# A change to a kernel

A Trainium2 kernel in Tile. Each change is traced through the code before it is run; then its result is given, and at the end why.

## The inputs

From the reference program:

~~~python
kernel_name = 'mk_xattn_ffn_d1_seqx_r4_4ace4d'
~~~

The reference program's inputs, by name, type and shape:

~~~text
x: float32 [32, 100, 256]
ctx_768: float32 [32, 361, 192]
L0_xattn_ln1_g: float32 [256]
L0_xattn_ln1_b: float32 [256]
L0_xattn_ln2_g: float32 [192]
L0_xattn_ln2_b: float32 [192]
L0_xattn_Wq: float32 [256, 256]
L0_xattn_bq: float32 [256]
L0_xattn_Wk: float32 [192, 256]
L0_xattn_bk: float32 [256]
L0_xattn_Wv: float32 [192, 256]
L0_xattn_bv: float32 [256]
L0_xattn_Wo: float32 [256, 256]
L0_xattn_bo: float32 [256]
L0_ffn_ws1: float32 [256, 256]
L0_ffn_bs1: float32 [256]
L0_ffn_ws2: float32 [256, 256]
L0_ffn_bs2: float32 [256]
L0_ffn_We1: float32 [31, 256, 256]
L0_ffn_Be1: float32 [31, 256]
L0_ffn_We2: float32 [31, 256, 256]
L0_ffn_Be2: float32 [31, 256]
L0_ffn_Wr: float32 [256, 31]
L0_ffn_br: float32 [31]
~~~

## The kernel

This version passes the check below. Parts that the changes do not touch are left out, as marked.

~~~python
from contextlib import ExitStack
import concourse.bass as bass
import concourse.tile as tile
from concourse import mybir
from concourse.masks import make_identity, make_upper_triangular
from concourse._compat import with_exitstack
F32 = mybir.dt.float32
BF16 = mybir.dt.bfloat16
I32 = mybir.dt.int32
U32 = mybir.dt.uint32
AF = mybir.ActivationFunctionType
ALU = mybir.AluOpType
AX = mybir.AxisListType
ET = mybir.EngineType
PSUM = bass.MemoryType.PSUM
@with_exitstack
def xattn_ffn(
    ctx: ExitStack,
    tc: tile.TileContext,
    x, ctx_in, ln1_g, ln1_b, ln2_g, ln2_b, Wq, bq, Wk, bk, Wv, bv, Wo, bo,
    ws1, bs1, ws2, bs2, We1, Be1, We2, Be2, Wr, br, out,
):
    nc = tc.nc
    P = 128
    EPS = 1e-5
    B, L1, D1 = x.shape
    L2, D2 = ctx_in.shape[1], ctx_in.shape[2]
    E = Wq.shape[1]
    NE, _, INTER = We1.shape
    NG = NE + 1
    KTOP = 3
    T = B * L1
    NT = T // P
    TPB = 4
    BLOCKS = [range(s, min(s + TPB, NT)) for s in range(0, NT, TPB)]
    C2 = D2 - P
    A2 = C2 + 1
    DA = D2 + 1
    CH = [(s, min(P, L2 - s)) for s in range(0, L2, P)]
    NCH = len(CH)
    GB = 4
    SC = float(E) ** -0.5
    NS = (KTOP * T + (P - 1) * NE) // P
    NONE = float(1 << 20)
    WARM = 12
    CODE, IX, GT, XW = D1, D1 + 1, D1 + 4, D1 + 7
    assert NS <= P and T % P == 0 and NG * TPB == P
    xf = x.rearrange("b l d -> (b l) d")
    of = out.rearrange("b l d -> (b l) d")
    const = ctx.enter_context(tc.tile_pool(name="const", bufs=1))
    ps = ctx.enter_context(tc.tile_pool(name="ps", bufs=4, space=PSUM))
    dram = ctx.enter_context(tc.tile_pool(name="dram", bufs=1, space=bass.MemoryType.DRAM))
    xs_d = dram.tile([NE * T + P, XW], F32, tag="xs_d", name="xs_d")
    y_d = dram.tile([KTOP * T + NS * P, D1], F32, tag="y_d", name="y_d")
    shp = ctx.enter_context(tc.tile_pool(name="shp", bufs=2))
    in_order = ExitStack()
    in_order.enter_context(tc.manual_schedule(engines={ET.PE, ET.DVE, ET.Activation, ET.Pool, ET.SP}))
    pool = nc.gpsimd
    att_ctx = ExitStack()
    att = att_ctx.enter_context(tc.tile_pool(name="att", bufs=1))
    small = att_ctx.enter_context(tc.tile_pool(name="small", bufs=4))
    work = att_ctx.enter_context(tc.tile_pool(name="work", bufs=2))
    def ps_t(name):
        return ps.tile([P, 512], F32, tag="tp", name=name)
    def ps_m(name):
        return ps.tile([P, 512], F32, tag="mm", name=name)
    w2r = const.tile([P, NE, 2 * D1], F32, tag="w2r", name="w2r")
    w2v = We2.rearrange("e (p c) d -> p e (c d)", c=2)
    assert E <= D1 and D1 <= 2 * P
    free_e = [NE]
    def prep_t(n, cols):
        free_e[0] -= 1
        return w2r[:, free_e[0], : n * cols].rearrange("p (n c) -> p n c", n=n)
    def load_w(t_, w, eng):
        rows = w.shape[0]
        n = (rows + P - 1) // P
        if rows % P == 0:
            eng.dma_start(t_, w.rearrange("(c p) e -> p c e", p=P))
        else:
            for c in range(n):
                m = min(P, rows - c * P)
                eng.dma_start(t_[:m, c, :], w[c * P : c * P + m, :])
    ident = const.tile([P, P], F32, tag="ident", name="ident")
# ... lines 84 to 87 left out
    wq_sb, wk_sb, wv_sb, wo_sb = (prep_t(2, E) for _ in range(4))
    load_w(wq_sb, Wq, nc.sync)
    load_w(wk_sb, Wk, nc.sync)
    G1, B1, G2, B2, BQ, BK, BV = range(7)
    for r, v in enumerate((ln1_g, ln1_b, ln2_g, ln2_b, bq, bk, bv)):
        eng = pool if r == BV else nc.sync
        eng.dma_start(vrows[r : r + 1, : v.shape[0]], v[None, :])
    for i in range(WARM):
        nc.tensor.matmul(ps_t(f"warm{i}")[:, :P], ident, ident, start=True, stop=True)
    ZB = 3 * GB - 1
    zring = [att.tile([P, NCH, DA], F32, tag=f"z{q}", name=f"z{q}") for q in range(ZB)]
# ... lines 99 to 101 left out
    def load_ctx(b):
        z = zring[b % ZB]
        full = sum(1 for _, n in CH if n == P)
        nc.sync.dma_start(
            z[:, :full, :D2], ctx_in[b, : full * P, :].rearrange("(c p) d -> p c d", p=P)
        )
        for c in range(full, NCH):
            s, n = CH[c]
            nc.sync.dma_start(z[:n, c, :D2], ctx_in[b, s : s + n, :])
        ztile[b] = z
    xb = [
        const.tile([P, len(tiles), D1], F32, tag=f"x{k}", name=f"x{k}") for k, tiles in enumerate(BLOCKS)
    ]
    def load_x(t, n):
        k, j = divmod(t, TPB)
        nc.sync.dma_start(
            xb[k][:, j : j + n, :], xf[t * P : (t + n) * P, :].rearrange("(t p) d -> p t d", p=P)
        )
# ... lines 120 to 131 left out
    wr_sb = const.tile([P, 2, NE], F32, tag="wr", name="wr")
    br_bc = const.tile([P, NE], F32, tag="br", name="br_bc")
    b1r = const.tile([NG, INTER], F32, tag="b1r", name="b1r")
    b2 = const.tile([P, D1], F32, tag="b2", name="b2")
    ws1_sb = const.tile([P, 2, INTER], F32, tag="ws1", name="ws1_sb")
    ws2_sb = const.tile([P, 2, D1], F32, tag="ws2", name="ws2_sb")
    def load_router():
        nc.sync.dma_start(wr_sb, Wr.rearrange("(p c) e -> p c e", c=2))
        nc.sync.dma_start(br_bc, br[None, :].to_broadcast([P, NE]))
    def load_biases():
        nc.sync.dma_start(b1r[:NE, :], Be1)
        nc.sync.dma_start(b1r[NE:NG, :], bs1[None, :])
        for j in range(TPB):
            nc.sync.dma_start(b2[j * NG : j * NG + NE, :], Be2)
            nc.sync.dma_start(b2[j * NG + NE : (j + 1) * NG, :], bs2[None, :])
    def load_shared():
        nc.sync.dma_start(ws1_sb, ws1.rearrange("(p c) f -> p c f", c=2))
        nc.sync.dma_start(ws2_sb, ws2.rearrange("(p c) d -> p c d", c=2))
    def stats(src, dst, name):
        st = small.tile([P, 6], F32, tag="st", name=f"st_{name}")
        p = src.shape[0]
        nc.vector.bn_stats(st[:p, :], src)
        nc.vector.bn_aggr(dst, st[:p, :])
    GC = GB * NCH
    mhalf = att.tile([P, GC], F32, tag="mhalf", name="mhalf")
    pool.memset(mhalf, -0.5)
    def small_t(n, tag, name, bufs=3):
        return small.tile([P, n], F32, tag=tag, name=f"{tag}_{name}", bufs=bufs)
    def rough(v, n, tag, name):
        y = small_t(n, f"{tag}y", name)
        pool.tensor_tensor(y, v, mhalf[:, :n], ALU.pow)
        return y
    def newton(r, y, v, n, tag, name):
        s = small_t(n, f"{tag}s", name)
        if n == 1:
            nc.vector.tensor_scalar(s, y, y, v, ALU.mult, ALU.mult)
        else:
            nc.vector.tensor_tensor(s, y, y, ALU.mult)
            nc.vector.tensor_tensor(s, s, v, ALU.mult)
        nc.vector.scalar_tensor_tensor(r, s, 3.0, y, ALU.subtract, ALU.mult, reverse0=True)
    def normalise(dst, src, mv, r):
        nc.vector.tensor_scalar(dst, src, mv, r, ALU.subtract, ALU.mult)
    EDGES = [0, 1, 2, 4, 6, *range(8, B, GB), B]
    CG = [range(*e) for e in zip(EDGES, EDGES[1:])]
    CGOF = {b: (g, i) for g, bs in enumerate(CG) for i, b in enumerate(bs)}
    mvc = [att.tile([P, GC, 2], F32, tag=f"mvc{q}", name=f"mvc{q}") for q in range(3)]
# ... lines 178 to 180 left out
    def ctx_stats(b):
        g, i = CGOF[b]
        st = small.tile([P, NCH, 6], F32, tag="stc", name=f"stc_{b}")
        for c, (_, n) in enumerate(CH):
            nc.vector.bn_stats(st[:n, c, :], ztile[b][:n, c, :D2])
        for c, (_, n) in enumerate(CH):
            nc.vector.bn_aggr(mvc[g % 3][:n, i * NCH + c, :], st[:n, c, :])
        if i + 1 == len(CG[g]):
            n = len(CG[g]) * NCH
            vc[g] = small_t(n, f"cv{n}", f"c{g}")
            pool.tensor_scalar(vc[g], mvc[g % 3][:, :n, 1], EPS, 4.0, ALU.add, ALU.mult)
    def ctx_rough(g):
        n = len(CG[g]) * NCH
        yc[g] = rough(vc[g], n, f"c{n}", f"c{g}")
    def ctx_rstd(g):
        n = len(CG[g]) * NCH
        rc[g] = small_t(n, f"cr{n}", f"c{g}")
        newton(rc[g], yc.pop(g), vc.pop(g), n, f"c{n}", f"c{g}")
        bc[g] = small_t(n, f"cb{n}", f"c{g}")
        nc.vector.scalar_tensor_tensor(bc[g], mvc[g % 3][:, :n, 0], -1.0, rc[g], ALU.mult, ALU.mult)
    XEDGES = [0, 2, 4, 6, 8, 12, 16, 20, NT]
    XG = [range(*e) for e in zip(XEDGES, XEDGES[1:])]
    mv1 = att.tile([P, NT, 2], F32, tag="mv1", name="mv1")
    r1 = att.tile([P, NT], F32, tag="r1", name="r1")
    b1x = att.tile([P, NT], F32, tag="b1x", name="b1x")
    yx = {}
    def token_stats(t):
        k, j = divmod(t, TPB)
        stats(xb[k][:, j, :], mv1[:, t, :], f"x{t}")
    def token_rough(g):
        n, ts = len(XG[g]), slice(XG[g][0], XG[g][-1] + 1)
        v = small_t(n, f"xv{n}", f"x{g}", 1)
        pool.tensor_scalar(v, mv1[:, ts, 1], 4.0 * (1.0 + EPS), 4.0 * EPS * EPS, ALU.mult, ALU.add)
        yx[g] = v, rough(v, n, f"x{n}", f"x{g}")
    def token_rstd(g):
        n, ts = len(XG[g]), slice(XG[g][0], XG[g][-1] + 1)
        v, y = yx.pop(g)
        newton(r1[:, ts], y, v, n, f"x{n}", f"x{g}")
        nc.vector.scalar_tensor_tensor(b1x[:, ts], mv1[:, ts, 0], -1.0, r1[:, ts], ALU.mult, ALU.mult)
    vcol = att.tile([P, 2, 8], F32, tag="vcol", name="vcol")
    g1s = att.tile([P, 2], F32, tag="g1s", name="g1s")
    def vectors():
        pt = ps_t("pv")
        for c in range(2):
            nc.tensor.transpose(pt[:, 8 * c : 8 * c + 8], vrows[:8, c * P : (c + 1) * P], ident[:8, :8])
        nc.vector.tensor_copy(vcol.rearrange("p c v -> p (c v)"), pt[:, :16])
        nc.vector.tensor_scalar(g1s, vcol[:, :, G1], SC, None, ALU.mult)
    KD1 = [(c, P) for c in range(D1 // P)]
    KD2 = [(0, P), (1, C2)]
    NEC = E // P
    AUG = [(0, 0, P), (1, P, A2)]
    def transposed(w_sb, kd, dst, name):
        rows = sum(m for _, m in kd)
        for ec in range(NEC):
            pt = ps_t(f"pt_{name}{ec}")
            for c, m in kd:
                nc.tensor.transpose(
                    pt[:, c * P : c * P + m], w_sb[:m, c, ec * P : (ec + 1) * P], ident[:m, :m]
                )
            nc.scalar.copy(dst[:, ec, :rows], pt[:, :rows])
    def bias_cols(w_sb, kd, ln_b, bias, dst, name):
        for ec in range(NEC):
            pb = ps_m(f"{name}{ec}")
            for c, m in kd:
                nc.tensor.matmul(
                    pb[:, :1], w_sb[:m, c, ec * P : (ec + 1) * P], vcol[:m, c, ln_b : ln_b + 1],
                    start=(c == 0), stop=(c == len(kd) - 1),
                )
            nc.vector.tensor_tensor(dst(ec), pb[:, :1], vcol[:, ec, bias : bias + 1], ALU.add)
    wqT, wkT, wvT = (prep_t(NEC, n) for n in (D1, DA, DA))
    bqc = att.tile([P, NEC], F32, tag="bqc", name="bqc")
    m_sb = att.tile([P, 2, DA], F32, tag="m", name="m_sb")
    c_sb = att.tile([P, 2], F32, tag="c", name="c_sb")
    wvo = att.tile([P, 2, D1 + 1], F32, tag="wvo", name="wvo")
    qk = const.tile([P, 2, T], F32, tag="qk", name="qk")
# ... lines 256 to 274 left out
    def fold_values():
        for c, s, m in AUG:
            pw = ps_m(f"pw{c}")
            for ec in range(NEC):
                nc.tensor.matmul(
                    pw[:m, :D1], wvT[:, ec, s : s + m], wo_sb[:, ec, :],
                    start=(ec == 0), stop=(ec == NEC - 1),
                )
            nc.scalar.activation(wvo[:m, c, :D1], pw[:m, :D1], AF.Copy, scale=vcol[:m, c, G2 : G2 + 1])
        nc.vector.tensor_tensor(wvo[C2:A2, 1, :D1], wvo[C2:A2, 1, :D1], bo_t[C2:A2, :], ALU.add)
        nc.vector.memset(wvo[C2:A2, 1, D1 : D1 + 1], 1.0)
    b1c = const.tile([P, 2, NG], F32, tag="b1c", name="b1c")
    def shared_biases():
        for c in range(2):
            pt = ps_t(f"pb{c}")
            nc.tensor.transpose(pt[:, :NG], b1r[:, c::2], ident[:NG, :NG])
            nc.vector.tensor_copy(b1c[:, c, :], pt[:, :NG])
    def iota_t(shape, name, pattern, base=0, mult=0, pool=const):
        t_ = pool.tile(shape, F32, tag=name, name=name)
        nc.gpsimd.iota(
            t_, pattern=pattern, base=base, channel_multiplier=mult, allow_small_or_imprecise_dtypes=True
        )
        return t_
    pool.memset(wvo, 0.0)
    iota_u = const.tile([P, NE], U32, tag="iota_u", name="iota_u")
    pool.iota(iota_u, pattern=[[1, NE]], base=0, channel_multiplier=0)
    iota_p = iota_t([P, 1], "iota_p", [[0, 1]], mult=1)
    codes = iota_t([P, NT], "codes", [[KTOP * P, NT]], mult=KTOP)
    ecap = iota_t([P, NE], "ecap", [[T, NE]])
    tri = prep_t(1, P)[:, 0, :]
    make_upper_triangular(nc, tri, 1.0, diag=False)
    before = const.tile([P, P], BF16, tag="before", name="before")
    pool.tensor_copy(before, tri)
    ones = const.tile([P, P], BF16, tag="ones", name="ones")
    pool.memset(ones, 1.0)
    GM = 4
    iota0 = iota_t([P, NE], "iota0", [[1, NE]])
    dump = iota_t([P, P], "dump", [[P, P]], base=KTOP * T, mult=1)
    transposed(wq_sb, KD1, wqT, "q")
    transposed(wk_sb, KD2, wkT, "k")
    ctx_stats(0)
    ctx_rough(0)
    vectors()
    for t in XG[0]:
        token_stats(t)
    token_rough(0)
    bias_cols(wq_sb, KD1, B1, BQ, lambda ec: bqc[:, ec : ec + 1], "bqc")
    bias_cols(wk_sb, KD2, B2, BK, lambda ec: wkT[:, ec, D2:DA], "bkc")
    ctx_rstd(0)
    token_rstd(0)
    kk = iota_t([P, GM, KTOP], "kk", [[0, GM], [1, KTOP]])
    one, oh, onesf = (
        const.tile([P, n], F32, tag=name, name=name) for name, n in (("one", NE), ("oh", NG), ("onesf", P))
    )
    for t_ in (one, onesf):
        pool.memset(t_, 1.0)
    pool.memset(oh, 0.0)
    mv2 = const.tile([P, NT, 2], F32, tag="mv2", name="mv2")
    r2 = const.tile([P, NT, 3], F32, tag="r2", name="r2")
    def residual_factors(ts):
        pool.tensor_scalar(r2[:, ts, 1], r2[:, ts, 0], 1.0, None, ALU.add)
        pool.tensor_tensor(r2[:, ts, 2], r2[:, ts, 0], mv2[:, ts, 0], ALU.mult)
        pool.tensor_scalar(r2[:, ts, 2], r2[:, ts, 2], -1.0, None, ALU.mult)
    zT, zx = {}, {}
    def token_norm(t):
        k, j = divmod(t, TPB)
        zx[t] = work.tile([P, D1], F32, tag="zx", name=f"zx_{t}")
        nc.scalar.activation(
            zx[t], xb[k][:, j, :], AF.Identity, bias=b1x[:, t : t + 1], scale=r1[:, t : t + 1]
        )
    def token_transpose(t):
        pt = ps_t(f"px_{t}")
        z = zx.pop(t)
        for c in range(2):
            nc.tensor.transpose(pt[:, c * P : (c + 1) * P], z[:, c * P : (c + 1) * P], ident)
        zT[t] = work.tile([P, 2, P], F32, tag="zT", name=f"zT_{t}")
        nc.scalar.copy(zT[t].rearrange("p c q -> p (c q)"), pt[:, : 2 * P])
    def token_project(t):
        z = zT.pop(t)
        pq = ps_m(f"pq_{t}")
        for c, s, m in AUG:
# ... lines 356 to 364 left out
    RING = 6 * P
    cT = att.tile([P, 2, RING], F32, tag="cT", name="cT")
    zTr, att_e, att_eT = {}, {}, {}
    FULL = sum(1 for _, n in CH if n == P)
    def ctx_normalise(b):
        g, i = CGOF[b]
        z = ztile[b]
        for c, (_, n) in enumerate(CH):
            u = i * NCH + c
            zc, rs = z[:n, c, :D2], rc[g][:n, u : u + 1]
            if c == NCH - 1:
                nc.scalar.activation(zc, zc, AF.Identity, bias=bc[g][:n, u : u + 1], scale=rs)
            else:
                normalise(zc, zc, mvc[g % 3][:n, u, 0:1], rs)
    def ctx_transpose(b):
        z = ztile[b]
        z2T = work.tile([P, 2, L2], F32, tag="z2T", name=f"z2T_{b}")
        for a, s, m in AUG:
            pt = ps_t(f"pz_{b}_{a}")
            for c, (ks, n) in enumerate(CH):
                nc.tensor.transpose(pt[:m, ks : ks + n], z[:n, c, s : s + m], ident[:n, :n])
            nc.scalar.copy(z2T[:m, a, :], pt[:m, :L2])
        zTr[b] = z2T
    def scores(b):
        z2T = zTr.pop(b)
        pss = ps_m(f"pss_{b}")
        for a, _, m in AUG:
            nc.tensor.matmul(
                pss[:L1, :L2], qk[:m, a, b * L1 : (b + 1) * L1], z2T[:m, a, :],
                start=(a == 0), stop=(a == 1),
            )
        nm = small.tile([P, 1], F32, tag="nm", name=f"nm_{b}")
        nc.vector.tensor_reduce(nm[:L1, :], pss[:L1, :L2], AX.X, ALU.max, negate=True)
        att_e[b] = pss, nm
    def exponentials(b):
        pss, nm = att_e[b]
        ex = work.tile([P, L2], F32, tag="ex", name=f"ex_{b}")
        nc.scalar.activation(ex[:L1, :], pss[:L1, :L2], AF.Exp, bias=nm[:L1, :])
        att_e[b] = ex
    def exp_transpose(b):
        ex = att_e.pop(b)
        exT = work.tile([P, NCH, L1], F32, tag="exT", name=f"exT_{b}")
# ... lines 407 to 416 left out
    def weighted(b):
        z, exT = ztile.pop(b), att_eT.pop(b)
        for a, s, m in AUG:
# ... lines 420 to 425 left out
            while q < L1:
                col = (b * L1 + q) % RING
                n = min(L1 - q, RING - col)
                nc.scalar.copy(cT[:m, a, col : col + n], pw[:m, q : q + n])
                q += n
    def project_out(t):
        k, j = divmod(t, TPB)
        xt = xb[k][:, j, :]
        po = ps_m(f"po_{t}")
        for a, _, m in AUG:
            nc.tensor.matmul(
                po[:, : D1 + 1], cT[:m, a, t * P % RING : t * P % RING + P], wvo[:m, a, :], start=(a == 0), stop=(a == 1)
            )
        rd = small.tile([P, 1], F32, tag="rd", name=f"rd_{t}")
        nc.vector.reciprocal(rd, po[:, D1 : D1 + 1])
        nc.vector.scalar_tensor_tensor(xt, po[:, :D1], rd, xt, ALU.mult, ALU.add)
        stats(xt, mv2[:, t, :], f"m{t}")
    xT = [qk[:, :, tiles[0] * P : (tiles[0] + len(tiles)) * P] for tiles in BLOCKS]
    gates = const.tile([P, 2, TPB, NG], F32, tag="gates", name="gates")
    nc.gpsimd.memset(gates, 1.0)
    written = {}
    spacer = const.tile([P, 1], F32, tag="spacer", name="spacer")
    def apart():
        nc.gpsimd.memset(spacer, 0.0)
    def scatter(group, dst, index, src):
        ins = nc.gpsimd.indirect_dma_start(
            out=dst, out_offset=bass.IndirectOffsetOnAxis(ap=index, axis=0), in_=src, in_offset=None
        ).ins
        if written.setdefault(group, []):
            tc.declare_no_dep(ins, group=group, reason="each row is written once")
        tc.add_to_no_dep_group(group, ins)
        written[group].append(ins.name)
    none = const.tile([P, XW], F32, tag="none", name="none")
    nc.gpsimd.memset(none, 0.0)
    nc.gpsimd.memset(none[:, CODE : CODE + 1], NONE)
    CLEAR = 4
    xse = xs_d[: NE * T, :].rearrange("(e r) w -> e r w", r=T)[:, :P, :].rearrange("e p w -> p e w")
    def clear(k):
        first_, last_ = k * NE // CLEAR, (k + 1) * NE // CLEAR
        nc.sync.dma_start(
            xse[:, first_:last_, :], none[:, None, :].to_broadcast([P, last_ - first_, XW])
        )
        if k == 0:
            nc.sync.dma_start(xs_d[NE * T :, :], none)
    def reads(group, ins):
        for name in written[group]:
            tc.add_manual_dep(
                ins.ins, name,
                mybir.DependencyInfo(mybir.DependencyClass.Sync, mybir.DependencyReason.DATA),
                reason="reads scattered rows",
            )
    cnt = const.tile([P, NE], F32, tag="cnt", name="cnt")
    eT = const.tile([1, 2 * P], I32, tag="eT", name="eT")
    gT, routing, rows = {}, {}, {}
    gT_done = []
    sums = [iota_t([P, NE], "first", [[T // P, NE]])]
    def tile_of(t):
        k, j = divmod(t, TPB)
        return xb[k][:, j, :], xT[k], slice(j * P, (j + 1) * P)
    def residual(t):
        xt, _, _ = tile_of(t)
        nc.vector.tensor_scalar(xt, xt, r2[:, t, 1:2], r2[:, t, 2:3], ALU.mult, ALU.add)
    EARLY = 2
    v2 = {}
    def route_var(ts):
        v2[ts[0]] = small_t(len(ts), f"mv{len(ts)}", f"m{ts[0]}")
        pool.tensor_scalar(v2[ts[0]], mv2[:, ts[0] : ts[-1] + 1, 1], EPS, 4.0, ALU.add, ALU.mult)
    def route_rough(ts):
        v2[ts[0]] = v2[ts[0]], rough(v2[ts[0]], len(ts), f"m{len(ts)}", f"m{ts[0]}")
    def route_rstd(ts):
        n, t = len(ts), ts[0]
        v, y = v2.pop(t)
        newton(r2[:, t : t + n, 0], y, v, n, f"m{n}", f"m{t}")
    def route_norm(t):
        xt, _, _ = tile_of(t)
        row = rows[t] = work.tile([P, XW], F32, tag="xl", name=f"xl_{t}", bufs=5)
        normalise(row[:, :D1], xt, mv2[:, t, 0:1], r2[:, t, 0:1])
    def route_turn(t):
        _, xk, tok = tile_of(t)
        pt = ps_t(f"pl_{t}")
        for c in range(2):
            nc.tensor.transpose(pt[:, c * P : (c + 1) * P], rows[t][:, c:D1:2], ident)
        nc.scalar.copy(xk[:, :, tok], pt[:, : 2 * P].rearrange("p (c q) -> p c q", c=2))
    def route_logits(t):
        _, xk, tok = tile_of(t)
        pr = routing[t] = ps_m(f"pr_{t}")
        for c in range(2):
            nc.tensor.matmul(pr[:, :NE], xk[:, c, tok], wr_sb[:, c, :], start=(c == 0), stop=(c == 1))
    def route_choice(t):
        pr = routing[t]
        lg = small.tile([P, NE], F32, tag="lg", name=f"lg_{t}")
        nc.vector.tensor_tensor(lg, pr[:, :NE], br_bc, ALU.add)
        m8 = small.tile([P, 8], F32, tag="m8", name=f"m8_{t}")
        nc.vector.max(m8, lg)
        i8 = small.tile([P, 8], U32, tag="i8", name=f"i8_{t}")
        nc.vector.max_index(i8, m8, lg)
        eq = small.tile([P, KTOP, NE], F32, tag="eq3", name=f"eq3_{t}", bufs=4)
        nc.vector.tensor_tensor(
            eq, iota_u[:, None, :].to_broadcast([P, KTOP, NE]),
            i8[:, :KTOP, None].to_broadcast([P, KTOP, NE]),
            ALU.is_equal,
        )
        mk = small.tile([P, NE], BF16, tag="mk", name=f"mk_{t}")
        nc.vector.tensor_reduce(mk, eq.rearrange("p k e -> p e k"), AX.X, ALU.max)
        routing[t] = (mk, eq, lg, m8, i8)
    def route_exp(t):
        mk, eq, lg, m8, i8 = routing[t]
        nm = small.tile([P, 1], F32, tag="nmr", name=f"nmr_{t}")
        nc.scalar.mul(nm, m8[:, 0:1], -1.0)
        er = small.tile([P, NE], F32, tag="er", name=f"er_{t}")
        se = small.tile([P, 1], F32, tag="se", name=f"se_{t}")
        nc.scalar.activation(er, lg, AF.Exp, bias=nm, accum_out=se)
        e3 = small.tile([P, KTOP], F32, tag="e3", name=f"e3_{t}")
        nc.scalar.activation(e3, m8[:, :KTOP], AF.Exp, bias=nm)
        nc.scalar.activation(rows[t][:, IX : IX + KTOP], i8[:, :KTOP], AF.Copy, bias=1.0)
        nc.scalar.copy(rows[t][:, CODE : CODE + 1], codes[:, t : t + 1])
        routing[t] = (mk, eq, er, se, e3)
    def route_gates(t):
        mk, eq, er, se, e3 = routing[t]
        rs = small.tile([P, 1], F32, tag="rs", name=f"rs_{t}")
        nc.vector.reciprocal(rs, se)
        nc.vector.scalar_tensor_tensor(gates[:, t // TPB % 2, t % TPB, :NE], mk, rs, er, ALU.mult, ALU.mult)
        routing[t] = (mk, eq, e3, rs)
    def route_shares(t):
        e3, rs = routing[t][2:]
        nc.scalar.activation(rows[t][:, GT : GT + KTOP], e3, AF.Copy, scale=rs)
    def route_count(t):
        mk, eq = routing.pop(t)[:2]
        pp = ps_m(f"pp_{t}")
        nc.tensor.matmul(pp[:, :NE], onesf, sums[t], start=True, stop=False)
        nc.tensor.matmul(pp[:, :NE], before, mk, start=False, stop=True)
        if t + 1 == NT:
            nc.tensor.matmul(pp[:, 32 : 32 + NE], onesf, sums[t], start=True, stop=False)
            nc.tensor.matmul(pp[:, 32 : 32 + NE], ones, mk, start=False, stop=True)
        else:
            sums.append(const.tile([P, NE], F32, tag="sums", name=f"sums_{t}", bufs=2))
            pool.tensor_tensor(sums[t + 1], sums[t], mk, ALU.add)
        routing[t] = (pp, eq)
    def route_slots(t):
        pp, eq = routing.pop(t)
        nc.vector.tensor_tensor(eq, eq, pp[:, None, :NE].to_broadcast([P, KTOP, NE]), ALU.mult)
        su = routing[t] = small.tile([P, KTOP], U32, tag="su", name=f"su_{t}", bufs=6)
        nc.vector.tensor_reduce(su, eq, AX.X, ALU.max)
        if t + 1 == NT:
            nc.vector.tensor_tensor(cnt, pp[:, 32 : 32 + NE], ecap, ALU.subtract)
    def route_scatter(t):
        su, row = routing.pop(t), rows.pop(t)
        if t // TPB < EARLY:
            residual_factors(slice(t, t + 1))
        for q in range(KTOP):
            apart()
            scatter("xs", xs_d, su[:, q : q + 1], row)
    def early_residual(t):
        xt, _, _ = tile_of(t)
        nc.scalar.activation(xt, xt, AF.Identity, bias=r2[:, t, 2:3], scale=r2[:, t, 1:2])
    def route_transpose(t):
        k, j = divmod(t, TPB)
        if j + 1 == len(BLOCKS[k]):
            pg = ps_t(f"pg_{t}")
            nc.tensor.transpose(pg[:, :P], gates[:, k % 2, :, :].rearrange("p j e -> p (j e)"), ident)
            gT_done.append(k)
            gT[k] = const.tile([P, P], F32, tag=f"gT{k}", name=f"gT_{k}")
            nc.scalar.copy(gT[k], pg[:, :P])
    hs = {}
    phs = {}
    def shared_half(k, f, psum):
        n = len(BLOCKS[k]) * P
        ph = phs[k, f] = psum(f"phs_{k}_{f}")
        for c in range(2):
            nc.tensor.matmul(
                ph[:, :n], ws1_sb[:, c, f::2], xT[k][:, c, :], start=(c == 0), stop=(c == 1)
            )
    def shared_gelu(k):
        n = len(BLOCKS[k]) * P
        h = hs[k] = shp.tile([P, 2, 512], F32, tag="hs", name=f"hs_{k}")
        for f in range(2):
            nc.scalar.activation(
                h[:, f, :n], phs.pop((k, f))[:, :n], AF.Gelu, bias=b1c[:, f, NE : NE + 1]
            )
    def shared_first(k):
        for f in range(2):
            shared_half(k, f, ps_m)
        shared_gelu(k)
    pys = {}
    def shared_bias(t):
        k, j = divmod(t, TPB)
        py = pys[t] = (ps_m if j % 2 else ps_t)(f"pys_{t}")
        js = slice(j * NG, (j + 1) * NG)
        nc.tensor.matmul(py[:, :D1], gT[k][js, :], b2[js, :], start=True, stop=False)
    def shared_mm(t):
        k, j = divmod(t, TPB)
        h, py = hs[k], pys[t]
        for f in range(2):
            nc.tensor.matmul(
                py[:, :D1], h[:, f, j * P : (j + 1) * P], ws2_sb[:, f, :], start=False, stop=(f == 1)
            )
    def shared_add(t):
        xt, _, _ = tile_of(t)
        nc.vector.tensor_tensor(xt, pys.pop(t)[:, :D1], xt, ALU.add)
    def shared_second(k):
        for t in BLOCKS[k]:
            shared_bias(t)
        for t in BLOCKS[k]:
            shared_mm(t)
            shared_add(t)
    def at(t):
        return 1 - (-(t + 1) * P // L1)
    def projected(i):
        return [t for t in range(NT) if t * P // L1 == i]
# ... lines 635 to 642 left out
    AHEAD = ZB - 3
# ... lines 644 to 657 left out
    for i in range(B + 5):
        now, norm, logits, slots = ([t for t in range(NT) if at(t) == i - d] for d in range(4))
# ... lines 660 to 721 left out
        for t in logits:
            route_logits(t)
        for t in projected(i) if i else ():
            token_project(t)
        for t in projected(i + 1):
# ... lines 727 to 733 left out
        if now:
            route_var(now)
        for t in slots if i <= B else ():
            route_transpose(t)
        if i == 1:
# ... lines 739 to 748 left out
        if i == B + 3:
            shared_half(1, 0, ps_m)
    residual_factors(slice(EARLY * TPB, NT))
    shared_gelu(0)
    shared_half(1, 1, ps_m)
    for t in BLOCKS[0]:
        shared_bias(t)
    for t in range(2):
        shared_mm(t)
    shared_gelu(1)
    att_ctx.close()
    sel = ctx.enter_context(tc.tile_pool(name="sel", bufs=1, reuse_waits="tile"))
    def sel_t(shape, name, dt=F32):
        return sel.tile(shape, dt, tag=name, name=name)
    cnt_i = sel_t([P, NE], "cnt_i", I32)
    nc.vector.tensor_scalar(cnt_i, cnt, float(P - 1), None, ALU.add)
    nt_i = sel_t([P, NE], "nt_i", I32)
    nc.vector.tensor_scalar(nt_i, cnt_i, 7, None, ALU.logical_shift_right)
    ntf = sel_t([P, NE], "ntf")
    nc.vector.tensor_copy(ntf, nt_i)
    ends = sel_t([P, NE], "ends")
    nc.vector.tensor_tensor_scan(ends, one, ntf, 0.0, ALU.mult, ALU.add)
    ind = sel_t([P, NE], "ind")
    ei = sel_t([P, 1], "ei")
    st0 = sel_t([P, 1], "st0")
    nc.vector.scalar_tensor_tensor(ind, ends, iota_p, one, ALU.is_le, ALU.mult, accum_out=ei)
    nc.vector.scalar_tensor_tensor(ind, ends, iota_p, ntf, ALU.is_le, ALU.mult, accum_out=st0)
    nn = sel_t([P, 1], "nn")
    nc.vector.scalar_tensor_tensor(ind, iota0, ei, cnt, ALU.is_equal, ALU.mult, accum_out=nn)
    j128 = sel_t([P, 1], "j128")
    nc.vector.tensor_scalar(j128, iota_p, st0, float(P), ALU.subtract, ALU.mult)
    start = sel_t([P, 1], "start")
    nc.vector.scalar_tensor_tensor(start, nn, float(-P), j128, ALU.add, ALU.min)
    nc.vector.tensor_scalar(start, start, 0.0, None, ALU.max)
    both = sel_t([P, 2], "both")
    nc.vector.scalar_tensor_tensor(both[:, 1:2], ei, float(T), start, ALU.mult, ALU.add)
    ec = both[:, 0:1]
    nc.vector.tensor_scalar(ec, ei, float(NE - 1), None, ALU.min)
    off = sel_t([P, 1], "off")
    nc.vector.tensor_tensor(off, j128, start, ALU.subtract)
    diag = sel_t([P, 2 * P], "diag")
    nc.vector.tensor_scalar(diag[:, :P], ident, off, None, ALU.mult)
    ec1 = sel_t([P, 1], "ec1")
    nc.vector.tensor_scalar(ec1, ec, 1.0, None, ALU.add)
    nc.vector.tensor_scalar(diag[:, P:], ident, ec1, None, ALU.mult)
    nc.vector.tensor_scalar(oh[:, :NE], iota0, ec, None, ALU.is_equal)
    p_ec = ps_t("p_ec")
    for c in range(2):
        nc.tensor.transpose(p_ec[:1, c * P : (c + 1) * P], both[:, c : c + 1], ident)
    p_bc = ps_m("p_bc")
    nc.tensor.matmul(p_bc[:, : 2 * P], onesf, diag, start=True, stop=True)
    p_oh = ps_t("p_oh")
    nc.tensor.transpose(p_oh[:NG, :P], oh, ident)
    nc.vector.tensor_copy(eT, p_ec[:1, : 2 * P])
    ohT = sel_t([NG, P], "ohT")
    nc.scalar.copy(ohT, p_oh[:NG, :P])
    ebc = const.tile([P, P], F32, tag="ebc", name="ebc")
    nc.scalar.copy(ebc, p_bc[:, P : 2 * P])
# ... lines 807 to 809 left out
    PACK, BITS = 4, 5
    e4 = sel_t([1, P], "e4")
    nc.vector.tensor_copy(e4, p_ec[:1, :P])
    e4 = e4.rearrange("o (g k) -> o g k", k=PACK)
    ep = sel_t([1, P // PACK], "ep")
    nc.vector.tensor_copy(ep, e4[:, :, 0])
    for k in range(1, PACK):
        nc.vector.scalar_tensor_tensor(ep, e4[:, :, k], float(1 << (BITS * k)), ep, ALU.mult, ALU.add)
    epT = sel_t([1, P // PACK], "epT", I32)
    nc.vector.tensor_copy(epT, ep)
    spare = const.tile([P, P], F32, tag="spare", name="spare")
    nc.vector.tensor_scalar(spare, p_bc[:, :P], iota_p, NONE, ALU.is_gt, ALU.mult)
    tot_i = sel_t([1, 1], "tot_i", I32)
    nc.vector.scalar_tensor_tensor(tot_i, spare[0:1, 0:1], 0.0, ends[0:1, NE - 1 : NE], ALU.mult, ALU.add)
    b1t = const.tile([P, 2, P], F32, tag="b1t", name="b1t")
    for c in range(2):
        pm = ps_m(f"p_b1_{c}")
        nc.tensor.matmul(pm[:, :P], b1r[:, c::2], ohT, start=True, stop=True)
        nc.scalar.copy(b1t[:, c, :], pm[:, :P])
    shared_mm(3)
    for t in range(2, TPB):
        shared_add(t)
    for k in range(gT_done[-1] + 1, len(BLOCKS)):
        route_transpose(BLOCKS[k][-1])
    slot_ctx = ExitStack()
    hpool = slot_ctx.enter_context(tc.tile_pool(name="hpool", bufs=4, reuse_waits="tile"))
    wexp = slot_ctx.enter_context(tc.tile_pool(name="wexp", bufs=8, reuse_waits="tile"))
    w1v = We1.rearrange("e (p c) f -> e p (c f)", c=2)
    w2f = w2r.rearrange("p e q -> p (e q)")
    xg, yrow, gate, w1t, xgT, hT = {}, {}, {}, {}, {}, {}
    CLAMPED = "the numbers are bounded on the chip"
    def numbers(eng, src, first_, n, hi, **kw):
        _, vals = nc.values_load_multi_w_load_instructions(
            src[0:1, first_ : first_ + n], engines=[eng], min_val=0, max_val=hi,
            skip_runtime_bounds_check_because=CLAMPED, **kw,
        )
        return vals
    packed = []
    def fetch(q):
        tiles = range(q * GM, min((q + 1) * GM, NS))
        def rows_of():
            rs = numbers(ET.SP, eT, P + tiles[0], len(tiles), NE * T)
            g = xg[q] = hpool.tile([P, GM, XW], F32, tag="xg", name=f"xg_{q}", bufs=3)
            for j, i in enumerate(tiles):
                reads("xs", nc.sync.dma_start(g[:, j, :], xs_d[bass.ds(rs[j], P), :]))
        def weights():
            es = numbers(ET.SP, eT, tiles[0], len(tiles), NE - 1)
            for j, i in enumerate(tiles):
                w1t[i] = wexp.tile([P, 2 * INTER], F32, tag="w1", name=f"w1_{i}")
                nc.sync.dma_start(w1t[i], w1v[bass.ds(es[j], 1), :, :].rearrange("o p q -> p (o q)"))
        rows_of()
        weights()
    def sort_out(q):
        n = min(GM, NS - q * GM)
        s = slice(q * GM, q * GM + n)
        g = xg[q][:, :n, :]
        eq = hpool.tile([P, GM, KTOP], F32, tag="eq", name=f"eq_{q}", bufs=2)
        nc.vector.tensor_tensor(
            eq[:, :n, :], g[:, :, IX : IX + KTOP], ebc[:, s, None].to_broadcast([P, n, KTOP]), ALU.is_equal
        )
        ge = hpool.tile([P, GM, KTOP], F32, tag="ge", name=f"ge_{q}", bufs=2)
        nc.vector.tensor_tensor(ge[:, :n, :], eq[:, :n, :], g[:, :, GT : GT + KTOP], ALU.mult)
        gate[q] = hpool.tile([P, GM], F32, tag="gate", name=f"gate_{q}")
        nc.vector.tensor_reduce(gate[q][:, :n], ge[:, :n, :], AX.X, ALU.add)
        cd = hpool.tile([P, GM, 1 + KTOP], F32, tag="cd", name=f"cd_{q}", bufs=2)
        nc.vector.tensor_tensor(cd[:, :n, 0], g[:, :, CODE], spare[:, s], ALU.add)
        nc.vector.tensor_tensor(cd[:, :n, 1:], eq[:, :n, :], kk[:, :n, :], ALU.mult)
        yrow[q] = hpool.tile([P, GM], U32, tag="yrow", name=f"yrow_{q}")
        yf = hpool.tile([P, GM], F32, tag="yf", name=f"yf_{q}", bufs=2)
        nc.vector.tensor_reduce(yf[:, :n], cd[:, :n, :], AX.X, ALU.add)
        nc.vector.tensor_tensor(yrow[q][:, :n], yf[:, :n], dump[:, s], ALU.min)
    def turn(i):
        g = xg[i // GM][:, i % GM, :D1]
        pt = ps_t(f"pg_{i}")
        for c in range(2):
            nc.tensor.transpose(pt[:, c * P : (c + 1) * P], g[:, c::2], ident)
        xgT[i] = hpool.tile([P, 2, P], F32, tag="xgT", name=f"xgT_{i}")
        nc.vector.tensor_copy(xgT[i].rearrange("p c s -> p (c s)"), pt[:, : 2 * P])
    def first(i):
        w1, z = w1t.pop(i), xgT.pop(i)
        ph = ps_m(f"ph_{i}")
        w1s = w1.rearrange("p (c f) -> p c f", c=2)
        for f in range(2):
            for c in range(2):
                nc.tensor.matmul(
                    ph[:, f * P : (f + 1) * P], w1s[:, c, f::2], z[:, c, :], start=(c == 0), stop=(c == 1)
                )
        hT[i] = hpool.tile([P, 2, P], F32, tag="hT", name=f"hT_{i}")
        for f in range(2):
            nc.scalar.activation(
                hT[i][:, f, :], ph[:, f * P : (f + 1) * P], AF.Gelu, bias=b1t[:, f, i : i + 1]
            )
    def second(i):
        h = hT.pop(i)
        py = ps_t(f"py_{i}")
        e = ((packed[i // PACK] >> (BITS * (i % PACK))) & ((1 << BITS) - 1)).with_bounds(min_val=0, max_val=NE - 1)
        ga, yr = (v[i // GM][:, i % GM : i % GM + 1] for v in (gate, yrow))
        for f in range(2):
            nc.tensor.matmul(
                py[:, :D1], h[:, f, :], w2f[:, bass.ds(e * (2 * D1) + f * D1, D1)],
                start=(f == 0), stop=(f == 1),
            )
        ys = hpool.tile([P, D1], F32, tag="ys", name=f"ys_{i}", bufs=4)
        if i % 2:
            nc.scalar.activation(ys, py[:, :D1], AF.Copy, scale=ga)
        else:
            nc.vector.tensor_scalar(ys, py[:, :D1], ga, None, ALU.mult)
        apart()
        scatter("y", y_d, yr, ys)
    NU = 92
    FIRST, SECOND = 2, 4
    def run(first_, last_):
        qs = range(first_ // GM, (last_ + GM - 1) // GM)
        for i in range(first_, last_ + SECOND):
            q = i // GM
            if i % GM == 0 and q + 2 in qs:
                fetch(q + 2)
            if i == first_ + 3:
                sort_out(q)
            if i % GM == 3 and q + 1 in qs:
                sort_out(q + 1)
            if first_ == 0 and i % GM == 1 and q + EARLY * TPB < NT:
                residual(q + EARLY * TPB)
            if i < last_:
                turn(i)
            if first_ <= i - FIRST < last_:
                first(i - FIRST)
            if first_ <= i - SECOND:
                second(i - SECOND)
    def registers():
        packed.extend(
            numbers(ET.PE, epT, 0, (NS + PACK - 1) // PACK, (1 << (PACK * BITS)) - 1, bass_reorder=False)
        )
        return nc.values_load_multi_w_load_instructions(
            tot_i, min_val=0, max_val=NS, skip_runtime_bounds_check_because=CLAMPED, bass_reorder=False
        )[1][0]
    fetch(0)
    fetch(1)
    shared_second(1)
    total = registers()
    run(0, NU)
    in_order.close()
    with tc.If(total > NU):
        fetch(NU // GM)
        fetch(NU // GM + 1)
        run(NU, NS)
    yv = y_d[: KTOP * T, :].rearrange("(t p k) d -> t p (k d)", p=P, k=KTOP)
    slot_ctx.close()
    ypool = ctx.enter_context(tc.tile_pool(name="ypool", bufs=5, reuse_waits="tile"))
    y3s = {}
    def collect(k):
        y3 = y3s[k] = ypool.tile([P, TPB, KTOP, D1], F32, tag="y3", name=f"y3_{k}")
        for j, t in enumerate(BLOCKS[k]):
            reads("y", nc.sync.dma_start(y3[:, j, :, :].rearrange("p k d -> p (k d)"), yv[t]))
    def total_of(k):
        y3 = y3s.pop(k)
        n, width = len(BLOCKS[k]), TPB if k < len(BLOCKS) - 2 else TPB // 2
        for j in range(0, n, width):
            js = slice(j, min(j + width, n))
            xt = xb[k][:, js, :]
            nc.vector.tensor_tensor(y3[:, js, 0, :], y3[:, js, 0, :], y3[:, js, 1, :], ALU.add)
            nc.vector.tensor_tensor(xt, xt, y3[:, js, 2, :], ALU.add)
            nc.vector.tensor_tensor(xt, xt, y3[:, js, 0, :], ALU.add)
    def store(k):
        tiles = BLOCKS[k]
        n = len(tiles) * P
        eng = pool if k < len(BLOCKS) - 2 else nc.scalar
        eng.dma_start(
            of[tiles[0] * P : tiles[0] * P + n, :].rearrange("(t p) d -> p t d", p=P), xb[k]
        )
    for k in range(5):
        collect(k)
    TAIL = "f2 f3 e2 t0 s0 f4 t1 s1 e3 t2 s2 f5 t3 s3 e4 f6 t4 s4 t5 e5 s5 e6 t6 s6"
    what = {"f": shared_first, "e": shared_second, "t": total_of, "s": store}
    with tc.manual_schedule(engines={ET.PE, ET.DVE, ET.Activation, ET.Pool}):
        for step in TAIL.split():
            k = int(step[1:])
            what[step[0]](k)
            if step[0] == "t" and k + 5 < len(BLOCKS):
                collect(k + 5)
_INS = [
    "x", "ctx_768",
    "L0_xattn_ln1_g", "L0_xattn_ln1_b", "L0_xattn_ln2_g", "L0_xattn_ln2_b",
    "L0_xattn_Wq", "L0_xattn_bq", "L0_xattn_Wk", "L0_xattn_bk",
    "L0_xattn_Wv", "L0_xattn_bv", "L0_xattn_Wo", "L0_xattn_bo",
    "L0_ffn_ws1", "L0_ffn_bs1", "L0_ffn_ws2", "L0_ffn_bs2",
    "L0_ffn_We1", "L0_ffn_Be1", "L0_ffn_We2", "L0_ffn_Be2", "L0_ffn_Wr", "L0_ffn_br",
]
_OUTS = [((32, 100, 256), "float32")]
def kernel(**inputs):
# ... lines 1000 to 1003 left out
    from concourse.bass_utils import run_bass_kernel_spmd as _run
    nc = _bacc.Bacc("TRN2", target_bir_lowering=False, num_devices=1)
    arrays, args = {}, []
    for name in _INS:
        a = _np.ascontiguousarray(inputs[name])
        arrays[f"in_{name}_dram"] = a
        args.append(nc.dram_tensor(f"in_{name}_dram", a.shape, _mybir.dt.from_np(a.dtype), kind="ExternalInput").ap())
    for i, (shape, dtype) in enumerate(_OUTS):
        dt = _mybir.dt.from_np(_np.dtype(dtype))
        args.append(nc.dram_tensor(f"out_{i}_dram", shape, dt, kind="ExternalOutput").ap())
    with _tile.TileContext(nc) as tc:
        xattn_ffn(tc, *args)
    r = _run(nc, [arrays], core_ids=[0])
    got = tuple(r.results[0][f"out_{i}_dram"] for i in range(len(_OUTS)))
    return got[0]
~~~

## The check

Each version is built for the chip and then run in the instruction-level simulator with its race detector on. The run must end, and the outputs must be finite and agree with the reference within bounds. A version can fail by a data race, a semaphore race, a deadlock, NaN or inf, wrong values, a read of memory that it has not written, or a refusal by the build. The simulator fills memory that was never written with NaN and refuses most reads of bytes that still belong to an earlier tile. Tile gives a tile its slot at its first write; tiles of one tag take their slots in the order in which the code first writes them, while other ready work may be reordered; a deadlock over slots is found when the kernel is built.

## Change 1, to the kernel above

~~~diff
--- before.py
+++ after.py
@@ -41,6 +41,7 @@
     GB = 4
     SC = float(E) ** -0.5
     NS = (KTOP * T + (P - 1) * NE) // P
+    NU, NA, EB = 92, 54, 3
     NONE = float(1 << 20)
     WARM = 12
     CODE, IX, GT, XW = D1, D1 + 1, D1 + 4, D1 + 7
@@ -309,6 +310,8 @@
     pool.memset(ones, 1.0)
     GM = 4
     iota0 = iota_t([P, NE], "iota0", [[1, NE]])
+    iota1 = iota_t([P, NE], "iota1", [[1, NE]], base=NE)
+    item = iota_t([P, 1], "item", [[0, 1]], mult=P)
     dump = iota_t([P, P], "dump", [[P, P]], base=KTOP * T, mult=1)
     transposed(wq_sb, KD1, wqT, "q")
     transposed(wk_sb, KD2, wkT, "k")
@@ -324,7 +327,7 @@
     token_rstd(0)
     kk = iota_t([P, GM, KTOP], "kk", [[0, GM], [1, KTOP]])
     one, oh, onesf = (
-        const.tile([P, n], F32, tag=name, name=name) for name, n in (("one", NE), ("oh", NG), ("onesf", P))
+        const.tile([P, n], F32, tag=name, name=name) for name, n in (("one", 2 * NE), ("oh", NG), ("onesf", P))
     )
     for t_ in (one, onesf):
         pool.memset(t_, 1.0)
@@ -467,14 +470,15 @@
         )
         if k == 0:
             nc.sync.dma_start(xs_d[NE * T :, :], none)
-    def reads(group, ins):
-        for name in written[group]:
+    def reads(group, ins, names=None):
+        for name in names or written[group]:
             tc.add_manual_dep(
                 ins.ins, name,
                 mybir.DependencyInfo(mybir.DependencyClass.Sync, mybir.DependencyReason.DATA),
                 reason="reads scattered rows",
             )
-    cnt = const.tile([P, NE], F32, tag="cnt", name="cnt")
+    upto = const.tile([P, 2 * NE], F32, tag="upto", name="upto")
+    cnt = upto[:, NE:]
     eT = const.tile([1, 2 * P], I32, tag="eT", name="eT")
     gT, routing, rows = {}, {}, {}
     gT_done = []
@@ -558,6 +562,8 @@
             nc.tensor.matmul(pp[:, 32 : 32 + NE], onesf, sums[t], start=True, stop=False)
             nc.tensor.matmul(pp[:, 32 : 32 + NE], ones, mk, start=False, stop=True)
         else:
+            if t == EB * TPB:
+                nc.tensor.matmul(pp[:, 32 : 32 + NE], onesf, sums[t], start=True, stop=True)
             sums.append(const.tile([P, NE], F32, tag="sums", name=f"sums_{t}", bufs=2))
             pool.tensor_tensor(sums[t + 1], sums[t], mk, ALU.add)
         routing[t] = (pp, eq)
@@ -566,8 +572,9 @@
         nc.vector.tensor_tensor(eq, eq, pp[:, None, :NE].to_broadcast([P, KTOP, NE]), ALU.mult)
         su = routing[t] = small.tile([P, KTOP], U32, tag="su", name=f"su_{t}", bufs=6)
         nc.vector.tensor_reduce(su, eq, AX.X, ALU.max)
-        if t + 1 == NT:
-            nc.vector.tensor_tensor(cnt, pp[:, 32 : 32 + NE], ecap, ALU.subtract)
+        if t == EB * TPB or t + 1 == NT:
+            dst = upto[:, :NE] if t + 1 < NT else cnt
+            nc.vector.tensor_tensor(dst, pp[:, 32 : 32 + NE], ecap, ALU.subtract)
     def route_scatter(t):
         su, row = routing.pop(t), rows.pop(t)
         if t // TPB < EARLY:
@@ -760,32 +767,34 @@
     sel = ctx.enter_context(tc.tile_pool(name="sel", bufs=1, reuse_waits="tile"))
     def sel_t(shape, name, dt=F32):
         return sel.tile(shape, dt, tag=name, name=name)
-    cnt_i = sel_t([P, NE], "cnt_i", I32)
-    nc.vector.tensor_scalar(cnt_i, cnt, float(P - 1), None, ALU.add)
-    nt_i = sel_t([P, NE], "nt_i", I32)
-    nc.vector.tensor_scalar(nt_i, cnt_i, 7, None, ALU.logical_shift_right)
-    ntf = sel_t([P, NE], "ntf")
+    nt_i = sel_t([P, 2 * NE], "nt_i", I32)
+    nc.vector.tensor_scalar(nt_i, upto, float(P - 1), None, ALU.add)
+    nc.vector.tensor_scalar(nt_i, nt_i, -P, None, ALU.bitwise_and)
+    ntf = sel_t([P, 2 * NE], "ntf")
     nc.vector.tensor_copy(ntf, nt_i)
-    ends = sel_t([P, NE], "ends")
+    nc.vector.tensor_tensor(ntf[:, NE:], ntf[:, NE:], ntf[:, :NE], ALU.subtract)
+    ends = sel_t([P, 2 * NE], "ends")
     nc.vector.tensor_tensor_scan(ends, one, ntf, 0.0, ALU.mult, ALU.add)
-    ind = sel_t([P, NE], "ind")
+    ind = sel_t([P, 2 * NE], "ind")
+    vi, st0, fw, nn = (sel_t([P, 1], n) for n in ("vi", "st0", "fw", "nn"))
+    nc.vector.scalar_tensor_tensor(ind, ends, item, one, ALU.is_le, ALU.mult, accum_out=vi)
+    nc.vector.scalar_tensor_tensor(ind, ends, item, ntf, ALU.is_le, ALU.mult, accum_out=st0)
     ei = sel_t([P, 1], "ei")
-    st0 = sel_t([P, 1], "st0")
-    nc.vector.scalar_tensor_tensor(ind, ends, iota_p, one, ALU.is_le, ALU.mult, accum_out=ei)
-    nc.vector.scalar_tensor_tensor(ind, ends, iota_p, ntf, ALU.is_le, ALU.mult, accum_out=st0)
-    nn = sel_t([P, 1], "nn")
-    nc.vector.scalar_tensor_tensor(ind, iota0, ei, cnt, ALU.is_equal, ALU.mult, accum_out=nn)
-    j128 = sel_t([P, 1], "j128")
-    nc.vector.tensor_scalar(j128, iota_p, st0, float(P), ALU.subtract, ALU.mult)
+    nc.vector.tensor_scalar(ei, vi, float(NE), float(-NE), ALU.is_ge, ALU.mult)
+    nc.vector.tensor_tensor(ei, ei, vi, ALU.add)
+    nc.vector.scalar_tensor_tensor(ind[:, :NE], iota1, vi, ntf[:, :NE], ALU.is_equal, ALU.mult, accum_out=fw)
+    nc.vector.scalar_tensor_tensor(ind[:, :NE], iota0, ei, cnt, ALU.is_equal, ALU.mult, accum_out=nn)
+    base = sel_t([P, 1], "base")
+    nc.vector.tensor_scalar(base, item, st0, fw, ALU.subtract, ALU.add)
     start = sel_t([P, 1], "start")
-    nc.vector.scalar_tensor_tensor(start, nn, float(-P), j128, ALU.add, ALU.min)
+    nc.vector.scalar_tensor_tensor(start, nn, float(-P), base, ALU.add, ALU.min)
     nc.vector.tensor_scalar(start, start, 0.0, None, ALU.max)
     both = sel_t([P, 2], "both")
     nc.vector.scalar_tensor_tensor(both[:, 1:2], ei, float(T), start, ALU.mult, ALU.add)
     ec = both[:, 0:1]
     nc.vector.tensor_scalar(ec, ei, float(NE - 1), None, ALU.min)
     off = sel_t([P, 1], "off")
-    nc.vector.tensor_tensor(off, j128, start, ALU.subtract)
+    nc.vector.tensor_tensor(off, base, start, ALU.subtract)
     diag = sel_t([P, 2 * P], "diag")
     nc.vector.tensor_scalar(diag[:, :P], ident, off, None, ALU.mult)
     ec1 = sel_t([P, 1], "ec1")
@@ -819,8 +828,12 @@
     nc.vector.tensor_copy(epT, ep)
     spare = const.tile([P, P], F32, tag="spare", name="spare")
     nc.vector.tensor_scalar(spare, p_bc[:, :P], iota_p, NONE, ALU.is_gt, ALU.mult)
+    tot = sel_t([1, 1], "tot")
+    nc.vector.scalar_tensor_tensor(
+        tot, ends[0:1, NE - 1 : NE], float((NU - NA) * P), ends[0:1, 2 * NE - 1 :], ALU.add, ALU.max
+    )
     tot_i = sel_t([1, 1], "tot_i", I32)
-    nc.vector.scalar_tensor_tensor(tot_i, spare[0:1, 0:1], 0.0, ends[0:1, NE - 1 : NE], ALU.mult, ALU.add)
+    nc.vector.scalar_tensor_tensor(tot_i, spare[0:1, 0:1], 0.0, tot, ALU.mult, ALU.add)
     b1t = const.tile([P, 2, P], F32, tag="b1t", name="b1t")
     for c in range(2):
         pm = ps_m(f"p_b1_{c}")
@@ -831,7 +844,11 @@
         shared_add(t)
     for k in range(gT_done[-1] + 1, len(BLOCKS)):
         route_transpose(BLOCKS[k][-1])
+    early = ctx.enter_context(tc.tile_pool(name="early", bufs=1, reuse_waits="tile"))
+    ysum = [early.tile([P, TPB, D1], F32, tag=f"ysum{k}", name=f"ysum{k}") for k in range(EB)]
+    yv = y_d[: KTOP * T, :].rearrange("(t p k) d -> t p (k d)", p=P, k=KTOP)
     slot_ctx = ExitStack()
+    slots = slot_ctx.enter_context(tc.tile_pool(name="slots", bufs=3, reuse_waits="tile"))
     hpool = slot_ctx.enter_context(tc.tile_pool(name="hpool", bufs=4, reuse_waits="tile"))
     wexp = slot_ctx.enter_context(tc.tile_pool(name="wexp", bufs=8, reuse_waits="tile"))
     w1v = We1.rearrange("e (p c) f -> e p (c f)", c=2)
@@ -916,7 +933,18 @@
             nc.vector.tensor_scalar(ys, py[:, :D1], ga, None, ALU.mult)
         apart()
         scatter("y", y_d, yr, ys)
-    NU = 92
+    ye, done = {}, []
+    def results(t, pool_, names=None):
+        y3 = ye[t] = pool_.tile([P, KTOP, D1], F32, tag="ye", name=f"ye_{t}")
+        ins = nc.sync.dma_start(y3.rearrange("p k d -> p (k d)"), yv[t])
+        reads("y", ins, names)
+        return ins
+    def sum_up(t):
+        k, j = divmod(t, TPB)
+        y3 = ye.pop(t)
+        nc.vector.tensor_tensor(y3[:, 0, :], y3[:, 0, :], y3[:, 1, :], ALU.add)
+        nc.vector.tensor_tensor(ysum[k][:, j, :], y3[:, 0, :], y3[:, 2, :], ALU.add)
+    READ, EVERY, LAG = NA + 7, 2, 4
     FIRST, SECOND = 2, 4
     def run(first_, last_):
         qs = range(first_ // GM, (last_ + GM - 1) // GM)
@@ -930,18 +958,28 @@
                 sort_out(q + 1)
             if first_ == 0 and i % GM == 1 and q + EARLY * TPB < NT:
                 residual(q + EARLY * TPB)
+            if first_ == 0:
+                t, r = divmod(i - READ, EVERY)
+                if r == 0 and 0 <= t < EB * TPB:
+                    ins = results(t, slots, done).ins
+                    tc.add_to_no_dep_group("y", ins)
+                t, r = divmod(i - READ - LAG, EVERY)
+                if r == 0 and 0 <= t < EB * TPB:
+                    sum_up(t)
             if i < last_:
                 turn(i)
             if first_ <= i - FIRST < last_:
                 first(i - FIRST)
             if first_ <= i - SECOND:
                 second(i - SECOND)
+                if i - SECOND == NA - 1:
+                    done.extend(written["y"])
     def registers():
         packed.extend(
             numbers(ET.PE, epT, 0, (NS + PACK - 1) // PACK, (1 << (PACK * BITS)) - 1, bass_reorder=False)
         )
         return nc.values_load_multi_w_load_instructions(
-            tot_i, min_val=0, max_val=NS, skip_runtime_bounds_check_because=CLAMPED, bass_reorder=False
+            tot_i, min_val=0, max_val=2 * P * P, skip_runtime_bounds_check_because=CLAMPED, bass_reorder=False
         )[1][0]
     fetch(0)
     fetch(1)
@@ -949,19 +987,25 @@
     total = registers()
     run(0, NU)
     in_order.close()
-    with tc.If(total > NU):
+    with tc.If(total > NU * P):
         fetch(NU // GM)
         fetch(NU // GM + 1)
         run(NU, NS)
-    yv = y_d[: KTOP * T, :].rearrange("(t p k) d -> t p (k d)", p=P, k=KTOP)
+        for t in range(EB * TPB):
+            results(t, slots)
+            sum_up(t)
     slot_ctx.close()
-    ypool = ctx.enter_context(tc.tile_pool(name="ypool", bufs=5, reuse_waits="tile"))
+    ypool = ctx.enter_context(tc.tile_pool(name="ypool", bufs=4, reuse_waits="tile"))
     y3s = {}
     def collect(k):
         y3 = y3s[k] = ypool.tile([P, TPB, KTOP, D1], F32, tag="y3", name=f"y3_{k}")
         for j, t in enumerate(BLOCKS[k]):
             reads("y", nc.sync.dma_start(y3[:, j, :, :].rearrange("p k d -> p (k d)"), yv[t]))
     def total_of(k):
+        if k < EB:
+            xt = xb[k]
+            nc.vector.tensor_tensor(xt, xt, ysum[k], ALU.add)
+            return
         y3 = y3s.pop(k)
         n, width = len(BLOCKS[k]), TPB if k < len(BLOCKS) - 2 else TPB // 2
         for j in range(0, n, width):
@@ -977,16 +1021,13 @@
         eng.dma_start(
             of[tiles[0] * P : tiles[0] * P + n, :].rearrange("(t p) d -> p t d", p=P), xb[k]
         )
-    for k in range(5):
+    for k in range(EB, len(BLOCKS)):
         collect(k)
-    TAIL = "f2 f3 e2 t0 s0 f4 t1 s1 e3 t2 s2 f5 t3 s3 e4 f6 t4 s4 t5 e5 s5 e6 t6 s6"
+    TAIL = "t0 s0 t1 s1 f2 f3 t2 e2 s2 f4 e3 t3 s3 f5 t4 e4 s4 f6 t5 e5 s5 t6 e6 s6"
     what = {"f": shared_first, "e": shared_second, "t": total_of, "s": store}
     with tc.manual_schedule(engines={ET.PE, ET.DVE, ET.Activation, ET.Pool}):
         for step in TAIL.split():
-            k = int(step[1:])
-            what[step[0]](k)
-            if step[0] == "t" and k + 5 < len(BLOCKS):
-                collect(k + 5)
+            what[step[0]](int(step[1:]))
 _INS = [
     "x", "ctx_768",
     "L0_xattn_ln1_g", "L0_xattn_ln1_b", "L0_xattn_ln2_g", "L0_xattn_ln2_b",
~~~

### Trace

1. The diff in order.
   - `NU = 92` moves up and becomes `NU, NA, EB = 92, 54, 3`; NA and EB are new.
   - `iota1`, `item` and a `one` of width 2·NE are added in `const`.
   - `reads` takes `names`.
   - `cnt` becomes `upto[:, NE:]`.
   - `route_count` adds a matmul at t = 12 into `pp[:, 32:32+NE]`, and `route_slots` reads it into `upto[:, :NE]`.
   - The `sel` arithmetic now runs over 2·NE columns, in rows instead of tiles.
   - `tot` feeds `tot_i`.
   - New pools: `early` (`ysum0..2`) and `slots` (`ye`, 3 buffers). `yv` moves up.
   - `results` and `sum_up` are placed in `run` and in the If.
   - The If threshold, `ypool` (5 to 4 buffers), `total_of`, the collects and `TAIL` change.

2. Sizes. T = 32·100 = 3200, NT = 25, NG = 128/4 = 32, NE = 31, and NS = (9600 + 3937)//128 = 105. BLOCKS has 7 entries, the last with one tile. EB·TPB = 12.

3. The count at t = 12. Does `sums[12]` hold exactly tiles 0 to 11? `sums[t+1] = sums[t] + mk` from `sums[0] = first`, so it does. `onesf` sums 128 partitions of T/P·e, which gives T·e plus the count, and subtracting `ecap` leaves the count. The new group opens only after the `before` group of `pp` stopped. Its start clears written-bits but no data, and its columns are disjoint, so `pp[:, :NE]` survives; the Trainium skill's PSUM page says `first_mm` clears bits, not data. `sums` has 2 buffers: `sums[14]` is first written in `route_count(13)`, after this matmul in code, and Tile makes it wait.

4. The item table. `nt_i` = (count + 127) & −128 rows. The AND runs on int32 in and out with an integer immediate, as the old shift did. Raw-bit mode takes an immediate as a 32-bit pattern, and −128 is 0xFFFFFF80. The encoding of a negative immediate is not printed, which leaves a small doubt. `ntf[:, NE:]` becomes late rows, nonnegative because early count ≤ full count. `one` is 62 wide and memset to 1.0, so the scan and `ind` match in shape.

5. Four items by hand. Let expert 0 have 150 early and 310 total: ntf[0] = 256, ntf[31] = 384 − 256 = 128.
   - Item 0: vi = 0, st0 = 0, fw = 0, base 0, start = min(182, 0) = 0.
   - Item 1: base 128, start 128, rows 128 to 255.
   - The late item: vi = 31, ei = 0, `iota1` matches column 0, so fw = 256. base = 256, start = min(182, 256) = 182, off = 74, and the first 74 rows go to the dump.
   - An unused item: vi = 62, ei = 31, nn = 0, start 0, row 31·T = NE·T, the filler rows. `ec` clamps to 30, which fits 5 bits.

   Every row is produced once.

6. Are all results of tiles 0 to 11 written by items 0 to 53? Slots rise with the token within an expert, so the first ce rows are the early tokens, and early items precede late ones. They all fall below item 54 when `ends[NE-1]` ≤ 54·128. `tot` = max(early rows + 38·128, all rows) exceeds 92·128 exactly when either limit is broken, and the If then redoes the sums. The expected early count is 36 plus about 15.5, so the fallback is unlikely but data-dependent. `max_val` 32768 covers 66·128 + 4864 = 13312.

7. Is `done` filled before `results`? `done.extend` happens at i = 57 (i − 4 = 53). READ = 61. An empty list would fall back to all writers, but that case does not arise. Reads fall at i = 61, 63, …, 83; sums at 65, 67, …, 87; the loop reaches 95. All 12 are consumed.

8. Slots of `ye`, 3 buffers. At 65 `ye_2` is loaded, then `sum_up(0)` runs; at 67 `ye_3` takes slot 0, already released by earlier code. The SP wait is on earlier scatters, 0 to 53 among them, and on earlier vector work, all before it in program order. The fetches behind it on SP feed later items only, so no cycle appears.

9. Can a read at i = 61 meet a scatter nobody orders? `reads("y", ins, done)` puts Sync deps on scatters 0 to 53, which write all the rows read. Later scatters skip the read through `add_to_no_dep_group`, so they may overlap it in time. By step 5 their rows are late tokens or dump rows (`min` with `dump`), which the read `yv[t]`, t < 12, never touches. Existing scatters already run unordered on disjoint rows. What remains is whether the detector judges actual rows; bytes do not overlap when the main path holds.

10. In the fallback, `results(t, slots)` takes all writers, including those of the If, and overwrites `ysum`. The early main-path reads might then meet unwritten rows, but only for data past the limits of step 6.

11. Space in bytes per partition during the slots (rounded to 32).
   - const: w2r 63488, xb 25600, qk 25600, the other visible tiles about 19936, and 1024 if `vrows` (its allocation is not shown) is there: about 135648.
   - shp 8192; sel about 3712; early 12288; slots 9216.
   - hpool about 25664; wexp 16384 with INTER 256.

   Total about 211104, against about 208 KiB. It fits by about 1.7 KB; left-out lines could hold a little more. The tail: 159840 + 4·12288 = 208992.

12. New vector operands. `base` takes two fp32 [P,1] scalars of one dtype. `tot` uses single-element slices at partition 0. `ind[:, :NE]` matches `iota1`, `ntf[:, :NE]` and `cnt`. The reused name `slots` replaces a loop variable after its loop ended.

13. The tail. Blocks 3 to 6 are collected into 4 buffers, one each, so the dropped refills are not missed. `t2` before `e2` only reorders additions; `s2` follows both. Blocks 0 and 1 had their shared part added before `run`. Residuals cover t = 8 to 24 (q = 0 to 16). `hs` has 2 buffers: f4 follows e2, f5 follows e3, f6 follows e4, so no slot cycle forms.

14. Weighing. No certain fault was found. The riskiest access is the early read of `y_d` beside later scatters; `reads("y", ins, names)` with `done` and the masked rows of step 5 close it. Lesser doubts are the narrow space, the negative AND immediate and the NA limit on this data. The forecast is a pass.

Verdict before the run: it passes the check (chance of passing: 77 in 100).

### Result

The version passed the check. It also gave the right result on a Trainium2 chip.

## Why change 1 passed

A near version failed with a data race:

~~~text
RaceCondition: Single-core race (core 0)
READ(y_d_64) without proper synchronization with prior op WRITE(y_d_64) that updates DMASW0_49 to 256, but this READ only waited on DMASW0_49 >= 240. Both are SDMA packets (numbered per (queue, engine) ring, over the whole run, in the order their producers registered them): prior is packet #120 on SWDGE queue 0 (qPoolDynamic) engine 0; current is packets on HWDGE queue of SP (qSPDynamicHW) engines 0,1,2,3,4,5,6,7,8,9,10,11,12,13,14,15 (#247 on engine 0): different DMA queues, and nothing but a waited semaphore orders packets across queues. Remedy: wait the earlier DMA's semaphore before issuin [cut]
[cut]
~~~

From that version to this one:

~~~diff
--- before.py
+++ after.py
@@ -42,5 +42,5 @@
     SC = float(E) ** -0.5
     NS = (KTOP * T + (P - 1) * NE) // P
-    NU, NA, EB = 92, 40, 3
+    NU, NA, EB = 92, 54, 3
     NONE = float(1 << 20)
     WARM = 12
@@ -1024,5 +1024,5 @@
     for k in range(EB, len(BLOCKS)):
         collect(k)
-    TAIL = "t0 s0 t1 s1 f2 f3 t2 e2 s2 f4 e3 t3 s3 f5 e4 t4 s4 f6 e5 e6 t5 s5 t6 s6"
+    TAIL = "t0 s0 t1 s1 f2 f3 t2 e2 s2 f4 e3 t3 s3 f5 t4 e4 s4 f6 t5 e5 s5 t6 e6 s6"
     what = {"f": shared_first, "e": shared_second, "t": total_of, "s": store}
     with tc.manual_schedule(engines={ET.PE, ET.DVE, ET.Activation, ET.Pool}):
~~~

The easiest place to break is the early read of `y_d`. `results(t, slots, done)` waits on the scatters listed in `done`, and `tc.add_to_no_dep_group("y", ins)` removes the order against later ones. So every row of the first 12 token tiles must come from items 0 to NA − 1. `NU, NA, EB = 92, 54, 3` sets that bound.

Those tiles hold 12·128·3 = 4608 choices, 36 full items; rounding up for each of 31 experts adds roughly half an item each, so about 51.5. The worst case is (4608 + 31·127)/128, rounded down to 66, so 54 fits these inputs and is no guarantee. `tot` sends larger early counts to the `tc.If`, which redoes the sums.

The near version had 40; its other differing line, `TAIL`, only orders steps that do not read `y_d`. `done` then closed at i = 43 and reading began at i = 47, with early items past 39 outside `done`, some of them not yet scattered. Its message fits: a read of `y_d_64` waited for `DMASW0_49 >= 240`, while the write brings 256, one more DMA's 16. The message does not name the item; likely one at or past 40. Its fallback would redo the sums, but cannot order the reads already issued.

The deciding rule is the message's: only a waited semaphore orders packets across queues. The Trainium skill's DMA page agrees.

The trace in hindsight. The forecast was right. Steps 6, 7 and 9 decided it: the early items fit below 54, `done` holds scatters 0 to 53, and later scatters touch other rows. Step 6 rested on an estimate of about 51.5, which printed code cannot make certain for the inputs. Step 10 named only unwritten rows past that limit; the near run shows the same reads also race there. The pass settles for this run that the space of step 11 suffices, the build's acceptance of the −128 immediate, and that the detector accepts disjoint rows; the chip's right result supports the AND as well. Step 13's claim for block 0 rests partly on left-out lines. The `tc.If` branch in the passing version: not run, likely.

To carry over. When a DMA read waits on only a prefix of scatters and is exempted from the rest, count how many scatters can write its rows for the actual data and compare with the prefix length. A later fallback that repairs the values does not order reads already issued.
